# A change to a kernel

A Trainium2 kernel in raw Bass. Each change is traced through the code before it is run; then its result is given, and at the end why.

## The inputs

From the reference program:

~~~python
kernel_name = 'mk_xattn_ffn_d4_seqx_r8_908b7e'
~~~

The reference program's inputs, by name, type and shape:

~~~text
x: float32 [4, 256, 128]
ctx_1024: float32 [4, 256, 128]
itok_BxS_0_7: int32 [4, 256]
itok_BxS_0_4092: int32 [4, 256]
mask_1x1xSxS2_bk1: bool [1, 1, 256, 256]
mask_BxS2_bf1: bool [4, 256]
L0_xattn_w_q: float32 [128, 1024]
L0_xattn_w_k: float32 [128, 1024]
L0_xattn_w_v: float32 [128, 1024]
L0_xattn_w_o: float32 [1024, 128]
L0_ffn_wqkv: float32 [2, 128, 1536]
L0_ffn_q_scale: float32 [2, 64]
L0_ffn_k_scale: float32 [2, 64]
L0_ffn_wo: float32 [2, 512, 128]
L0_ffn_ln_g: float32 [2, 128]
L0_ffn_ln_b: float32 [2, 128]
L0_ffn_w1: float32 [2, 128, 682]
L0_ffn_b1: float32 [2, 682]
L0_ffn_w2: float32 [2, 341, 128]
L0_ffn_b2: float32 [2, 128]
L1_xattn_g_x: float32 [128]
L1_xattn_b_x: float32 [128]
L1_xattn_g_l: float32 [128]
L1_xattn_b_l: float32 [128]
L1_xattn_Wq: float32 [128, 1024]
L1_xattn_Wkv: float32 [128, 2048]
L1_xattn_Wout: float32 [1024, 128]
L1_xattn_g_o: float32 [128]
L1_xattn_b_o: float32 [128]
L1_ffn_router_w: float32 [8, 128]
L1_ffn_w_fc: float32 [8, 512, 128]
L1_ffn_w_proj: float32 [8, 128, 512]
L1_ffn_shared_fc: float32 [512, 128]
L1_ffn_shared_proj: float32 [128, 512]
L2_xattn_Wqj: float32 [128, 128]
L2_xattn_Wkj: float32 [128, 128]
L2_xattn_Wvj: float32 [128, 128]
L2_xattn_Wqi: float32 [128, 128]
L2_xattn_Wki: float32 [128, 128]
L2_xattn_Wvi: float32 [128, 128]
L2_xattn_Wout: float32 [128, 128]
L2_xattn_gain: float32 []
L2_xattn_council_weights: float32 [2]
L2_ffn_router_w: float32 [4, 128]
L2_ffn_rn_g: float32 [128]
L2_ffn_rn_b: float32 [128]
L2_ffn_w1: float32 [4, 128, 256]
L2_ffn_ln_g: float32 [4, 256]
L2_ffn_ln_b: float32 [4, 256]
L2_ffn_w2: float32 [4, 256, 128]
L2_ffn_on_g: float32 [128]
L2_ffn_on_b: float32 [128]
L3_ffn_attn_nw: float32 [128]
L3_ffn_attn_nb: float32 [128]
L3_ffn_wg: float32 [128, 8]
L3_ffn_inter_w: float32 [8, 128, 512]
L3_ffn_inter_b: float32 [8, 512]
L3_ffn_output_w: float32 [8, 512, 128]
L3_ffn_output_b: float32 [8, 128]
L3_ffn_res_inter_w: float32 [128, 512]
L3_ffn_res_inter_b: float32 [512]
L3_ffn_res_output_w: float32 [512, 128]
L3_ffn_res_output_b: float32 [128]
L3_ffn_res_coef: float32 [128, 2]
~~~

## The kernel

This version passes the check below. Parts that the changes do not touch are left out, as marked.

~~~python
import numpy as np
import concourse.bass as bass
from concourse import mybir
from contextlib import ExitStack
F32 = mybir.dt.float32
BF16 = mybir.dt.bfloat16
I32 = mybir.dt.int32
U32 = mybir.dt.uint32
U8 = mybir.dt.uint8
ALU = mybir.AluOpType
ACT = mybir.ActivationFunctionType
AX = mybir.AxisListType
B, S, D = 4, 256, 128
P = 128
NT = S // P
T = B * NT
LB = 2
LT = LB * NT
DH = 64
H16, H8 = 16, 8
BANK = 512
HID = 341
HC = [(0, 128), (128, 128), (256, HID - 256)]
NE1, FF = 8, 512
NE2, H2 = 4, 256
# ... lines 26 to 31 stand in the diff
LN_EXP = "natural_log_exp_and_others"
def linker(engine, sem):
    count = [0]
# ... lines 35 to 39 left out
class Net:
# ... lines 41 to 43 left out
    def sb(self, name, shape, dt=F32):
        return self.es.enter_context(self.nc.sbuf_tensor(name, shape, dt))
    def sem(self, name):
        return self.es.enter_context(self.nc.semaphore(name))
    def signals(self, n):
        return self.pool[:n]
# ... lines 50 to 53 left out
        last = nc.vector.bn_stats(net.stats[:, t, :], rows(t))
    link(last)
    for t in range(n):
        last = nc.vector.bn_aggr(net.mv[:, t, :], net.stats[:, t, :])
# ... lines 58 to 63 left out
def dve_rsqrt(nc, dve, link, net, n, seed_ready, k, out, factor=1.0):
# ... lines 65 to 71 left out
        last = nc.vector.tensor_scalar(out(t), rows(t), net.mv[:, t, 0:1], net.rstd[:, t:t + 1],
                                       ALU.subtract, ALU.mult)
    return last
def empty_projections(nc, engine, copy, net, outs, banks, which, tile_ready, emptied, first=0):
# ... lines 76 to 86 left out
        self.blocks, self.products, at = [], [], 0
# ... lines 88 to 97 left out
class PairAttention:
    CHUNK = 256
    LAG = 3
    def __init__(self, net, pairs, sems, banks):
        self.net, self.pairs, self.N = net, pairs, len(pairs)
        self.score_bank, self.turn_bank, self.out_bank = banks
        (self.scores_ready, self.masked, self.exped, self.inverted, self.normed, self.turned, self.act_copied,
         self.dve_copied, self.pv_done, self.out_copied) = sems
# ... lines 106 to 119 left out
    def pe_scores(self, nc, pe, s):
        kind, where = self.pairs[s]
# ... lines 122 to 132 left out
    def pe_turn(self, nc, pe, u):
        net, kind = self.net, self.pairs[u // 2][0]
# ... lines 135 to 141 left out
        net, (kind, where) = self.net, self.pairs[s]
# ... lines 143 to 146 left out
        for k, at, n, q in kind.products:
# ... lines 148 to 166 left out
    def act(self, nc, act, between, first, steps, before_out):
        net = self.net
        for s in range(first, steps):
            if self.has(s):
                kind = self.pairs[s][0]
# ... lines 172 to 181 left out
            if self.has(p):
                before_out(p)
                act.wait_ge(self.pv_done, self.count(p))
                kind, where = self.pairs[p]
# ... lines 186 to 191 left out
        net, width = self.net, self.pairs[u // 2][0].width
# ... lines 193 to 197 left out
        net, ns = self.net, self.pairs[u // 2][0].ns
# ... lines 199 to 202 left out
    def dve(self, nc, dve, between, first, steps):
        net = self.net
        for s in range(first, steps):
            if self.has(s - 1):
                self.dve_invert(nc, dve, 2 * s - 1)
            if self.has(s):
                kind, where = self.pairs[s]
# ... lines 210 to 227 left out
    def pool(self, nc, pool, between, first, steps):
        net = self.net
        for s in range(first, steps):
            for part, u in ((0, 2 * s - 1), (2, 2 * s)):
                if self.has(u // 2):
                    pool.wait_ge(self.inverted, self.units(u))
                    kind = self.pairs[u // 2][0]
# ... lines 235 to 241 left out
    def __init__(self, net, at, var_ready, seed_ready, eps=1e-5):
        self.net, self.var_ready, self.seed_ready, self.eps = net, var_ready, seed_ready, eps
        self.tiles, self.scratch = slice(at, at + NT), slice(32 + at, 32 + at + NT)
    def stats(self, nc, link, rows):
        net, at = self.net, self.tiles.start
# ... lines 247 to 254 left out
        net, c = self.net, self.scratch
# ... lines 256 to 259 left out
        net, c, at = self.net, self.scratch, self.tiles.start
# ... lines 261 to 269 left out
class FirstCross:
    HP, RING, PV, OUT, QK = H16 // 2, 4, 4, 5, 6
    N = B * HP
    LAST = HP + 3
    LEAD = 5
    def __init__(self, net, sems):
        self.net, self.m = net, net.cross0
# ... lines 277 to 280 left out
        kind = Kind([(0, 0, S), (1, 0, S)], lambda p: net.mask0,
# ... lines 282 to 296 left out
        net, m, w = self.net, self.m, self.net.w0
# ... lines 298 to 337 left out
        net, m = self.net, self.m
# ... lines 339 to 359 left out
        net, m = self.net, self.m
# ... lines 361 to 408 left out
class LocalLayers:
    SLOTS, HP = 2 * B, H8 // 2
    N = SLOTS * HP
    MLP, FRONT = 5, 6
    def __init__(self, net, sems):
        self.net, self.m = net, net.local
# ... lines 415 to 421 left out
        kind = Kind([(0, 0, P), (1, P // 2, S)], lambda at: net.band,
# ... lines 423 to 440 left out
        for step, at, piece in table:
# ... lines 442 to 445 left out
        net, m, FRONT, MLP, half = self.net, self.m, self.FRONT, self.MLP, self.half
# ... lines 447 to 469 left out
                last = nc.tensor.matmul(net.ps[:, FRONT + part, :], m["hT"][:, i % 2, t * P:(t + 1) * P],
                                        self.weights(i)["qkv"][:, part * BANK:(part + 1) * BANK], start=True, stop=True)
# ... lines 472 to 477 left out
                nc.tensor.matmul(net.ps[:, FRONT + t, :], m["hT"][:, i % 2, t * P:(t + 1) * P], self.weights(i)["qkv"][:, 2 * BANK:3 * BANK],
                                 start=True, stop=True).then_inc(self.v_ready, 1)
# ... lines 480 to 530 left out
                    last = nc.tensor.matmul(net.ps[:, MLP, t * P:(t + 1) * P], m["hid"][0:cn, c, t * P:(t + 1) * P],
                                            self.weights(i)["w2"][0:cn, c, :], start=c == 0, stop=c == len(HC) - 1)
# ... lines 533 to 546 left out
        net, m, FRONT, MLP = self.net, self.m, self.FRONT, self.MLP
# ... lines 548 to 594 left out
        net, m = self.net, self.m
# ... lines 596 to 616 left out
    def dve(self, nc, dve, link, before):
        net, m, FRONT, MLP, half = self.net, self.m, self.FRONT, self.MLP, self.half
# ... lines 619 to 628 left out
            nc.vector.tensor_copy(m["hT"][half, i % 2, 1:S], net.ps[half, FRONT + 1, 0:S - 1]).then_inc(self.zT_ready, 1)
# ... lines 630 to 649 left out
        def norm_k(i, t):
            dve.wait_ge(self.added, NT * i + t + 1)
            k = m["rot"][:, t, BANK:2 * BANK].rearrange("p (h d) -> p h d", d=DH)
            nc.vector.tensor_tensor(k, k, self.rnorm(i)[:, t, H8:16].unsqueeze(2).to_broadcast([P, H8, DH]), ALU.mult).then_inc(self.rotated, 1)
# ... lines 654 to 685 left out
                nc.vector.scalar_tensor_tensor(m["hid"][0:cn, c, :], net.ps[0:cn, MLP + c, 0:S], net.col("L0_b1", 6 * self.layer(i) + c)[0:cn],
                                               m["gate"][0:cn, c, :], ALU.add, ALU.mult).then_inc(self.hidden_ready, 1)
# ... lines 688 to 704 left out
class Slots:
    def __init__(self, net, sems, first):
        (self.var_ready, self.seed_ready, self.rows_ready, self.copied, self.turned, self.columns_ready, self.logits_ready, self.exp_in,
         self.exp_out, self.mask_ready, self.places_ready, self.places_read, self.slots_ready) = sems
        self.net, self.m, self.r, self.first = net, net.late, net.small, first
        self.maps = net.late["maps"]
# ... lines 711 to 713 left out
    def tiles(self, b):
        return slice(b * NT, (b + 1) * NT)
# ... lines 716 to 718 left out
        return self.m["zx"][:, c, self.tiles(b), 0:D]
# ... lines 720 to 724 left out
        net = self.net
# ... lines 726 to 730 left out
        net = self.net
# ... lines 732 to 737 left out
        net, mask = self.net, self.r["mask"][:, self.tiles(b), :]
# ... lines 739 to 752 left out
    def act_exp(self, nc, act, b):
        act.wait_ge(self.exp_in, self.n(b))
        e = self.r["e"][:, self.tiles(b), 0:NE1]
        nc.scalar.activation(e, e, ACT.Exp).then_inc(self.exp_out, 1)
    def dve_constants(self, nc, link):
# ... lines 758 to 764 stand in the diff
                                     maps["full"].unsqueeze(1).to_broadcast([P, NE1, NE1]), ALU.add))
        link(nc.vector.tensor_tensor(maps["upto"], up.unsqueeze(2).to_broadcast([P, NE1, NE1]), up.unsqueeze(1).to_broadcast([P, NE1, NE1]),
# ... lines 767 to 773 left out
    def dve_compare(self, nc, dve, link, b, bank):
        r, ts = self.r, self.tiles(b)
# ... lines 776 to 778 left out
        nc.vector.tensor_tensor(r["e"][:, ts, 0:NE1], logits, spread(r["mx"][:, ts], NE1), ALU.subtract).then_inc(self.exp_in, 1)
    def dve_shares(self, nc, dve, link, b):
        r, ts = self.r, self.tiles(b)
# ... lines 782 to 789 left out
    def dve_choose(self, nc, link, b):
        r, ts = self.r, self.tiles(b)
# ... lines 792 to 799 left out
    def dve_mark(self, nc, link, b):
        net, r, ts = self.net, self.r, self.tiles(b)
        eq = r["eq"][:, :, ts, 0:NE1]
        iota = net.iota[:, 0:NE1].unsqueeze(1).to_broadcast([P, NT, NE1])
        for c in range(2):
# ... lines 805 to 815 stand in the diff
        link(nc.vector.tensor_tensor(r["place"][:, ts, :], net.ps[:, bank, 0:NT * NE1].rearrange("p (t e) -> p t e", t=NT),
                                     base.unsqueeze(1).to_broadcast([P, NT, NE1]), ALU.add))
        nc.vector.tensor_tensor(base, base, net.ps[:, bank, NT * NE1:(NT + 1) * NE1], ALU.add).then_inc(self.places_read, 1)
    def dve_slots(self, nc, link, b):
        r, ts, slot = self.r, self.tiles(b), self.maps["slot"]
# ... lines 821 to 823 left out
        for c in range(2):
            last = nc.vector.reduce_sum(slot[:, c, ts], r["eq"][:, c, ts, :], AX.X)
# ... lines 826 to 832 stand in the diff
                                     in_=self.m["zx"][:, c, b * NT + t, :], in_offset=None).then_inc(self.net.scattered, 16)
class SecondCross:
    HP, RING, OUT, KQ, V = H16 // 2, 4, 5, 6, 7
    HEADS = B * HP
    N = HEADS * NT
    PER = HP * NT
    LAST = PER + 4
# ... lines 840 to 842 left out
    LATE = (1, 3)
    TURN, LOGITS, PLACES = 4, 6, 10
    def __init__(self, net, sems, slots):
        self.net, self.m, self.slots = net, net.cross1, slots
        (self.k_ready, self.k_copied, self.q_ready, self.q_copied, self.v_ready, self.v_copied, self.o_ready, self.z_copied, self.z_var,
         self.z_seed, self.x_var, self.x_seed, self.biased, self.hn_ready, self.kv_turned, self.kv_copied) = sems
# ... lines 849 to 862 left out
    def projections(self, s, part):
        found = []
        for h in range(self.HEADS):
            late = h in self.LATE
# ... lines 867 to 871 left out
    def copies(self, s, part):
        found = []
        for h in range(self.HEADS):
            late = h in self.LATE
# ... lines 876 to 893 left out
    def pe(self, nc, pe, attn, before, middle):
        net, m, w = self.net, self.m, self.net.w1
# ... lines 896 to 918 left out
        def project_q(h):
            b, hp = divmod(h, self.HP)
            pe.wait_ge(self.k_copied, h + 1)
            if h in self.LATE:
                pe.wait_ge(middle.hidden_ready, len(HC) * (middle.SLOTS - 1 + self.LATE.index(h)))
# ... lines 924 to 941 left out
        def project_out(p):
            h, t = divmod(p, NT)
            b, hp = divmod(h, self.HP)
            pe.wait_ge(attn.out_copied, before.N + middle.N + p + 1)
# ... lines 946 to 954 left out
        def between(s, part):
# ... lines 956 to 962 left out
            for piece, step in ((self.slots.pe_turn, self.TURN), (self.slots.pe_logits, self.LOGITS), (self.slots.pe_places, self.PLACES)):
                b = self.routed(s, step)
# ... lines 965 to 971 stand in the diff
                pe.wait_ge(self.k_copied, s // NT + 1)
                pe.wait_ge(self.q_copied, s // NT + 1)
# ... lines 974 to 977 left out
    def act(self, nc, act, link):
        net, m = self.net, self.m
        def copy_k(h):
            act.wait_ge(self.k_ready, h + 1)
            nc.scalar.copy(m["k"][:, h % self.RING, :], net.ps[:, self.KQ, :]).then_inc(self.k_copied, 1)
        def copy_q(h):
            act.wait_ge(self.q_ready, h + 1)
            nc.scalar.copy(m["q"][:, h % self.RING, :], net.ps[:, self.KQ, 0:S]).then_inc(self.q_copied, 1)
# ... lines 986 to 1018 left out
    def dve(self, nc, dve, link, before, middle):
        net, m = self.net, self.m
        def copy_v(h):
            dve.wait_ge(self.v_ready, h + 1)
            nc.vector.tensor_copy(m["v"][:, h % self.RING, :, :].rearrange("p t n -> p (t n)"), net.ps[:, self.V, :]).then_inc(self.v_copied, 1)
        def copy_output(b):
            dve.wait_ge(self.o_ready, b + 1)
            nc.vector.tensor_copy(self.z(b), net.ps[:, self.OUT, 0:S].rearrange("p (t d) -> p t d", d=D)).then_inc(self.z_copied, 1)
        def between(s, part):
# ... lines 1028 to 1053 left out
            if part == 2:
# ... lines 1055 to 1067 left out
                    slots.dve_choose(nc, link, self.routed(s, 8))
                if self.routed(s, 9) is not None:
                    slots.dve_mark(nc, link, self.routed(s, 9))
# ... lines 1071 to 1077 stand in the diff
    def pool(self, nc, pool, before):
        def between(s, part):
# ... lines 1080 to 1089 left out
def attention_layers(net):
    nc = net.nc
    sems = list(net.signals(87))
    def take(n):
        taken = sems[:n]
        del sems[:n]
# ... lines 1096 to 1120 left out
    with nc.Block() as block:
        @block.sync
        def _(sp):
# ... lines 1124 to 1130 stand in the diff
            sp.wait_ge(a.x_added, B)
            sp.dma_start(net.w1["o"], d["L1_xattn_Wout"].rearrange("(c p) n -> p c n", p=P)).then_inc(net.w1o_loaded, 16)
            sp.dma_start(net.router1[:], d["router1"]).then_inc(net.before_loaded, 16)
# ... lines 1134 to 1139 stand in the diff
            sp.dma_start(net.proj[:], d["proj"]).then_inc(net.w1f_loaded, 16)
            for name, tile in (("w2q", net.w2x["q"]), ("w2k", net.w2x["k"]), ("w2v", net.w2x["v"]), ("w2o", net.w2x["o"]),
# ... lines 1142 to 1169 left out
def dve_top2(nc, dve, link, net, logits, ne, probs, exp_in, exp_out, k, guard, comb, t0=0, n=T):
    r, ts = net.small, slice(t0, t0 + n)
# ... lines 1172 to 1180 left out
        last = nc.vector.max(top[:, t, :], probs[:, t, :])
    link(last)
    for t in range(n):
        last = nc.vector.max_index(idx[:, t, :], top[:, t, :], probs[:, t, :])
# ... lines 1185 to 1189 left out
    iota = net.iota[:, 0:ne].unsqueeze(1).to_broadcast([P, n, ne])
# ... lines 1191 to 1194 left out
        last = nc.vector.tensor_tensor(eq[:, c], eq[:, c], spread(w2[:, :, c], ne), ALU.mult)
# ... lines 1196 to 1202 left out
HT = BANK // P
def half_tiles(j):
    return slice(HT * j, HT * j + HT)
# ... lines 1206 to 1208 left out
def pe_turn_rows(nc, net, src, banks, turned, halves=range(T * P // BANK)):
    for j, bank in zip(halves, banks):
        for t in range(HT):
            last = nc.tensor.transpose(net.ps[:, bank, t * P:(t + 1) * P], src[:, HT * j + t, :], net.ident[:])
# ... lines 1213 to 1232 stand in the diff
        for c in cs:
            i = 4 * j + c
# ... lines 1235 to 1246 left out
    def pe_turn_tile(pe, i):
        pe.wait_ge(tile_loaded[i], 32)
# ... lines 1249 to 1254 stand in the diff
            fc = net.d["fc"].rearrange("p e f -> p (e f)")
            def address(values, i, most):
                return nc.values_load(values[0:1, i:i + 1], engines=(mybir.EngineType.SP,), min_val=0, max_val=most,
                                      skip_runtime_bounds_check_because="the block map holds no other values")
            def load_weights(i):
                weights = address(tile_weights, i, (NE1 - 1) * FF)
                if i >= RING:
                    sp.wait_ge(h_ready, i - RING + 1)
                sp.dma_start(wfi[:, i % RING, :], fc[:, bass.ds(weights, FF)]).then_inc(tile_loaded[i], 16)
# ... lines 1264 to 1267 left out
            for i in range(NS):
                first = address(tile_rows, i, NE1 * CAP1 + (NE1 - 1) * P)
# ... lines 1270 to 1276 stand in the diff
                for c in range(2):
                    sp.dma_start(yin[:, c, ts, :], returned[:, c, ts, :]).then_inc(net.back_loaded[j], 16)
            for j in range(halves):
                sp.wait_ge(net.back_loaded[j], 32)
        @block.tensor
        def _(pe):
# ... lines 1283 to 1300 left out
            pe.wait_ge(relu_ready, 4 * halves)
            for i in range(NS + 2):
                if i == 0:
                    pe_turn_tile(pe, 0)
                if i < NS:
                    weights = nc.tensor.value_load(tile_weights[0:1, i:i + 1], min_val=0, max_val=(NE1 - 1) * FF)
                    pe.wait_ge(zT_copied, i + 1)
                    if i >= 2:
                        pe.wait_ge(h_squared, i - 1)
# ... lines 1310 to 1312 left out
                    last.then_inc(h_ready, 1)
                if i + 1 < NS:
                    pe_turn_tile(pe, i + 1)
                if i >= 2:
                    v = i - 2
                    pe.wait_ge(h_squared, v + 1)
                    if v >= 2:
                        pe.wait_ge(y_copied, v - 1)
                    for c in range(4):
                        last = nc.tensor.matmul(net.ps[:, OUT + v % 2, 0:D], hT[:, v % 3, c * P:(c + 1) * P],
                                                proj[:, c * D:][:, bass.ds(held[v % 3], D)], start=c == 0, stop=c == 3)
# ... lines 1324 to 1329 stand in the diff
            def shared(j, cs):
                for c in cs:
                    i = 4 * j + c
                    act.wait_ge(fc_ready, i + 1)
                    nc.scalar.activation(relu[:, c, :], net.ps[:, c, :], ACT.Relu).then_inc(relu_ready, 1)
                    act.wait_ge(relu_ready, i + 1)
                    nc.scalar.activation(hid[:, j, c, :], relu[:, c, :], ACT.Square).then_inc(hid_ready, 1)
# ... lines 1337 to 1346 left out
            nc.scalar.activation(folded[:, 0:2 * D], net.ps[:, FOLD, 0:2 * D], ACT.Copy, scale=D ** -0.5).then_inc(net.folded, 1)
# ... lines 1348 to 1350 left out
            for i in range(NS + 2):
                if i < NS:
                    act.wait_ge(h_ready, i + 1)
                    if i < 4:
                        act.wait_ge(hid_ready, 4 * halves)
                    else:
                        act.wait_ge(h_squared, i - 3)
                    nc.scalar.activation(relu[:, i % 4, :], net.ps[:, i % 2, :], ACT.Relu).then_inc(h_relu, 1)
                if i >= 2:
                    v = i - 2
                    act.wait_ge(y_ready, v + 1)
                    nc.scalar.activation(ys[:, v, :], net.ps[:, OUT + v % 2, 0:D], ACT.Copy, scale=tiles[:, v, D:D + 1]).then_inc(y_copied, 1)
        @block.gpsimd
        def _(pool):
# ... lines 1365 to 1371 left out
            nc.gpsimd.tensor_scalar(at[:, 1, :], at[:, 0, :], float(-(WIN - 1)), float(S - 1), ALU.max, ALU.min).then_inc(index_ready, 1)
# ... lines 1373 to 1378 left out
            nc.gpsimd.tensor_copy(index, at[:, 2, :]).then_inc(index_ready, 1)
            pool.wait_ge(index_ready, 4)
# ... lines 1381 to 1392 stand in the diff
            dve.wait_ge(net.windows_loaded, 16 * T)
            link(nc.vector.tensor_copy(rel[:], windows[:, :, WIN * D].bitcast(I32)))
# ... lines 1395 to 1404 left out
        def _(dve):
            link = linker(dve, dve_link)
            def blocks():
                a, b, n_blocks, ends, jump = (maps[k] for k in ("square", "cover", "blocks", "ends", "jump"))
                link(nc.vector.tensor_tensor(a, maps["base"].unsqueeze(2).to_broadcast([P, NE1, NE1]), maps["limit"], ALU.is_gt))
                link(nc.vector.reduce_sum(n_blocks, a, AX.X))
                link(nc.vector.tensor_tensor(a, maps["upto"], n_blocks.unsqueeze(1).to_broadcast([P, NE1, NE1]), ALU.mult))
# ... lines 1412 to 1416 left out
                link(nc.vector.tensor_tensor(b, b, jump.unsqueeze(1).to_broadcast([P, NS, NE1]), ALU.mult))
                link(nc.vector.reduce_sum(maps["rows"], b, AX.X))
                link(nc.vector.tensor_tensor(maps["rows"], maps["rows"], maps["step"], ALU.add))
# ... lines 1420 to 1425 stand in the diff
            link(nc.vector.tensor_tensor(z, z, net.row("L1_g_o", 0).unsqueeze(1).to_broadcast([P, NT, D]), ALU.mult))
            slots.dve_add_rows(nc, link, LAST)
            slots.dve_norm_rows(nc, dve, link, LAST)
            slots.dve_compare(nc, dve, link, LAST, ROUTE)
# ... lines 1430 to 1436 stand in the diff
            blocks()
            for j in range(halves):
                dve.wait_ge(proj_ready, j + 1)
                x = net.x_all[:, half_tiles(j), :]
                nc.vector.tensor_tensor(x, net.ps[:, SHARED[j], :].rearrange("p (t d) -> p t d", d=D), x, ALU.add).then_inc(added, 1)
            for k in range(NS + 1):
                if k < NS:
                    dve.wait_ge(zT_turned, k + 1)
                    if k >= 2:
                        dve.wait_ge(h_ready, k - 1)
                    nc.vector.tensor_copy(zTi[:, k % 2, :], net.ps[:, 5 + k % 2, 0:P]).then_inc(zT_copied, 1)
                if k >= 1:
                    i = k - 1
                    dve.wait_ge(h_relu, i + 1)
# ... lines 1451 to 1464 stand in the diff
    (dve_link, act_link, var_ready, seed_ready, rows_ready, turned, zT_ready, queries_ready, dots_done, exp_in, exp_out, weights_ready,
     first_mixed, mixed, mix_turned, mix_copied, out_ready) = net.signals(17)
    m = net.late
    z, zT, windows, folded, junk, mix, mixT = (m[n] for n in ("z", "zT", "windows", "folded", "junk", "mix", "mixT"))
    s6, vals, r, rel = net.s6, net.vals, net.small, net.relation
    halves = T // HT
    row = lambda t, k: windows[:, t, k * D:(k + 1) * D]
    query = lambda t, a: net.ps[:, t // 2, (t % 2 * 2 + a) * D:(t % 2 * 2 + a + 1) * D]
    with nc.Block() as block:
# ... lines 1474 to 1513 left out
        def _(act):
            link = linker(act, act_link)
            for j in range(halves):
                act_rsqrt_seed(nc, act, link, net, HT, var_ready, j + 1, seed_ready)
                act.wait_ge(turned, j + 1)
                nc.scalar.copy(zT[:, j * BANK:(j + 1) * BANK], net.ps[:, 4 + j, :]).then_inc(zT_ready, 1)
# ... lines 1520 to 1532 left out
        def _(dve):
# ... lines 1534 to 1541 left out
            def softmax(j, step):
                ts = slice(HT * j, HT * (j + 1))
# ... lines 1544 to 1547 left out
                if step == 0:
                    dve.wait_ge(dots_done, HT * (j + 1))
# ... lines 1550 to 1559 left out
                elif step == 4:
                    nc.vector.tensor_tensor(flat, flat, spread(mx, WIN), ALU.subtract).then_inc(exp_in, 1)
# ... lines 1562 to 1566 left out
                else:
                    nc.vector.tensor_tensor(flat, flat, spread(sm, WIN), ALU.mult).then_inc(weights_ready, 1)
# ... lines 1569 to 1598 left out
def layer2_experts(net):
# ... lines 1600 to 1603 left out
    z, hn, zT, hnT, hid, hidT, sums = (m[n] for n in ("z", "hn", "zT", "hnT", "hid_rows", "hidT", "sums"))
    comb = net.comb[:, :, 0:NE2]
    halves = T * P // BANK
    cut = lambda t, e: hid[:, t, e * H2:(e + 1) * H2]
    mine = {e: [(t, k) for t in range(T) for k in range(NE2) if (k < 2 or k == 2 and t % 2 == 1) == (e == "dve")] for e in ("dve", "act")}
    jobs = [(j, c) for j in range(halves) for c in range(2 * NE2)]
    with nc.Block() as block:
# ... lines 1611 to 1701 left out
        def _(dve):
# ... lines 1703 to 1730 left out
            for n in range(halves * NE2):
# ... lines 1732 to 1741 left out
                if e == NE2 - 1:
                    ts = slice(HT * j, HT * j + HT)
# ... lines 1744 to 1749 left out
def layer3_attention(net):
# ... lines 1751 to 1757 left out
    z, zT, probs, probsT = m["z"], m["zT"], m["probs3"], m["probsT3"]
    units = [(b, t) for b in range(B) for t in range(NT)]
    halves = T * P // BANK
# ... lines 1761 to 1833 left out
def layer3_experts(net, out):
# ... lines 1835 to 1840 left out
    at, start = {}, 0
    for name, n in dict(hot=T * NE3 * CAP, take=NE3 * T * P, a=T * D, aT=T * P, z=T * D, res=4 * T * P, sent=NE3 * CAP,
                        eo=NE3 * D, inter=2 * 4 * CAP, slots=T * P, diag=T * P).items():
        at[name] = net.arena[:, start:start + n]
# ... lines 1845 to 1853 left out
    iota, before, gate_w = net.w2f["in"], net.before, net.gate_w
# ... lines 1855 to 1863 left out
    with nc.Block() as block:
# ... lines 1865 to 1980 left out
                nc.gpsimd.tensor_scalar(take[:, e, :], at["slots"], net.col("L3_slot", e), None, ALU.is_equal).then_inc(take_ready, 1)
        @block.vector
        def _(dve):
# ... lines 1984 to 2014 left out
            nc.vector.tensor_tensor(r["mask"][:], net.iota[:, 0:NE3].unsqueeze(1).to_broadcast([P, T, NE3]), spread(idxf[:, :, 0], NE3),
                                    ALU.is_equal).then_inc(mask_ready, 1)
            dve.wait_ge(places_ready, 1)
            link(nc.vector.tensor_tensor(r["place"][:], net.ps[:, 3, 0:T * NE3].rearrange("p (t e) -> p t e", t=T), r["mask"][:], ALU.mult))
            loc, slot = mx[:, 0:T], mx[:, T:2 * T]
# ... lines 2020 to 2028 left out
            for t in range(T):
                nc.vector.tensor_scalar(hot[:, t, :], iota[:], slot[:, t:t + 1], None, ALU.is_equal).then_inc(hot_ready, 1)
# ... lines 2031 to 2054 left out
def start(net):
    nc, d, m = net.nc, net.d, net.first
    dve_link, act_link, loaded, ctx_loaded, mask_loaded, var_ready, seed_ready, rows_ready, turned, mask_ready, mask_spread = net.signals(11)
    halves = T * P // BANK
    with nc.Block() as block:
        @block.sync
        def _(sp):
            sp.dma_start(net.x_all, d["x"].rearrange("b (t p) d -> p (b t) d", p=P)).then_inc(loaded, 16)
            sp.dma_start(net.ident[:], d["ident"]).then_inc(loaded, 16)
            sp.dma_start(m["mask0_w"].rearrange("p (t k) -> p t k", t=NT), d["mask0"].rearrange("(t p) k -> p t k", p=P)).then_inc(loaded, 16)
            sp.dma_start(m["kmask_w"], d["kmask"].rearrange("b k -> (b k)").unsqueeze(0)).then_inc(mask_loaded, 16)
# ... lines 2066 to 2074 left out
            sp.dma_start(net.iota[:], d["iota"][:, 0:S]).then_inc(net.tables_loaded, 16)
            sp.dma_start(net.cols[:], d["cols"]).then_inc(net.tables_loaded, 16)
            sp.dma_start(net.rows[:], d["rows"]).then_inc(net.tables_loaded, 16)
            for table, name in ((net.cos_t, "cos"), (net.sin_t, "sin")):
                sp.dma_start(table[:, 0, :, :, :], d[name]).then_inc(net.tables_loaded, 16)
# ... lines 2080 to 2098 left out
        def _(dve):
            link = linker(dve, dve_link)
# ... lines 2101 to 2106 stand in the diff
            nc.vector.memset(net.small["p4"][:], -1.0)
            dve.wait_ge(loaded, 48)
            dve_norm_rows(nc, dve, link, net, rows_of(net.x_all), rows_of(m["z"]), T, 1e-5, var_ready, seed_ready, 1).then_inc(rows_ready, 1)
# ... lines 2110 to 2116 left out
def carve(region, sizes):
    at, start = {}, 0
    for name, size in sizes.items():
        assert start + size <= region.shape[1], (name, start + size, region.shape[1])
        at[name] = region[:, start:start + size]
        start += size
    return at
def program(nc, d, out):
    es = ExitStack()
    with es:
        net = Net(nc, es)
        net.d = d
        sb, sem = net.sb, net.sem
# ... lines 2130 to 2134 left out
        net.arena = arena
        at = carve(arena[:, 0:n_weights], weights)
        cut = lambda ap, c: ap.rearrange("p (c n) -> p c n", c=c)
        net.wf = [dict(qkv=at[f"wf_qkv{l}"], o=cut(at[f"wf_o{l}"], 4), w1=at[f"wf_1{l}"], w2=cut(at[f"wf_2{l}"], 3)) for l in range(2)]
        net.w1 = dict(q=at["w1q"], kv=at["w1kv"], o=cut(at["w1o"], 8))
        w0_region, work = arena[:, n_weights:n_weights + W0], arena[:, n_weights + W0:n_weights + W0 + WORK]
        w0 = carve(w0_region, dict(q=1024, k=1024, v=1024))
        net.w0 = dict(q=w0["q"], k=w0["k"], v=w0["v"], o=cut(at["w1o"], 8))
        att = carve(work, dict(probs=4 * BANK, probsT=4 * BANK, qT=8 * S, kT=16 * S, v=4096))
        net.probs, net.probsT = cut(att["probs"], 4), cut(att["probsT"], 4)
        first = carve(att["v"][:, 2048:4096], dict(zT=T * P, band=NT * S, causal=NT * S))
        net.zT_all = cut(first["zT"], B)
        net.first = dict(z=cut(att["probs"][:, 0:T * D], T), band=first["band"], causal=first["causal"],
                         mask0_w=att["probsT"][:, 0:NT * S // 4].bitcast(I32), kmask=cut(att["qT"][0:1, 0:1024].bitcast(BF16), B),
                         kmask_w=att["qT"][0:1, 1024:1024 + B * S // 4].bitcast(I32))
        net.ctx_all = cut(w0_region[:, 0:T * D], T)
        both = sb("experts", [P, 2 * (NE1 + 1) * FF])
        experts = carve(both[:], dict(fc=(NE1 + 1) * FF, proj=(NE1 + 1) * 4 * D))
        net.fc, net.proj = cut(experts["fc"], NE1 + 1), experts["proj"].rearrange("p (e c d) -> p e c d", e=NE1 + 1, c=4)
        early = carve(both[:], dict(sin=NT * 2 * BANK, squares=NT * 2 * BANK, spare=2 * NT * 2 * BANK, cn=T * D))
        net.cn_all = cut(early["cn"], T)
        net.kv_in = sb("kv_in", [P, 2, 2 * S])
        net.kmask_all = sb("kmask_all", [P, B, 2 * S], BF16)
        cross = carve(early["spare"], dict(qk=4 * 2 * S, v=4 * NT * P, out=4 * S))
        net.cross0 = dict(qk=cut(cross["qk"], 4), v=cross["v"].rearrange("p (r t n) -> p r t n", r=4, t=NT), out=cut(cross["out"], 4))
        halves = carve(w0_region, dict(kT0=4 * S, v0=NT * BANK, kT1=4 * S, v1=NT * BANK))
        local = {**carve(att["kT"], dict(qk=NT * 2 * BANK, out=4 * S, hn=NT * D, hnT=S, hT=2 * S)),
                 **carve(att["v"], dict(rot=NT * 2 * BANK, gate=3 * S, hid=3 * S))}
        net.local = dict(qT=att["qT"].rearrange("p (i c n) -> p i c n", i=2, c=4), kT=[cut(halves[f"kT{i}"], 4) for i in range(2)],
# ... lines 2164 to 2166 left out
                         sin=cut(early["sin"], NT), squares=cut(early["squares"], NT))
        rings = carve(arena[:, 0:n_weights], dict(q=4 * S, out=4 * S))
        rows = carve(local["hT"], dict(z=NT * D, hn=NT * D))
# ... lines 2170 to 2191 stand in the diff
                        windows=cut(l2_front["windows"], T), index=l2_front["index"].bitcast(U32), folded=l2_front["folded"],
                        mix=l2_front["mix"].rearrange("p (t a n) -> p t a n", t=T, a=2),
                        mixT=l2_front["mixT"].rearrange("p (t a n) -> p t a n", t=T, a=2), junk=cut(l2_back["junk"], 2 * WIN * T),
# ... lines 2195 to 2226 left out
        net.w1_loaded, net.w1_count = sem("w1_loaded"), 16 * 2
        net.w1o_loaded, net.ctx_loaded = sem("w1o_loaded"), sem("ctx_loaded")
# ... lines 2229 to 2236 stand in the diff
        net.w3_res, net.w3_gate, net.w3_experts = sem("w3_res"), sem("w3_gate"), sem("w3_experts")
        start(net)
# ... lines 2239 to 2244 left out
def rotary_tables():
# ... lines 2246 to 2248 left out
    base = (half + 0.4 * DH) / (1.4 * DH)
# ... lines 2250 to 2322 left out
~~~

## The check

Each version is built for the chip and then run in the instruction-level simulator with its race detector on. The run must end, and the outputs must be finite and agree with the reference within bounds. A version can fail by a data race, a semaphore race, a deadlock, NaN or inf, wrong values, a read of memory that it has not written, or a refusal by the build. The simulator fills memory that was never written with NaN and refuses most reads of bytes that still belong to an earlier tile.

## Change 1, to the kernel above

~~~diff
--- before.py
+++ after.py
@@ -26,6 +26,7 @@
 WIN = 3
 CAP1 = B * S
 NS = (2 * B * S + NE1 * (P - 1)) // P
+ROW1 = D + 3
 STARTS = S + WIN - 1
 NE3, CAP = 8, B * S // 8
 MASKED = -1.0e30
@@ -758,7 +759,10 @@
         net, maps = self.net, self.maps
         up, first_row = net.iota[:, 0:NE1], net.col("L3_slot", 0)
         link(nc.vector.tensor_scalar(maps["step"], net.iota[:, 0:NS], float(P), first_row, ALU.mult, ALU.add))
-        nc.vector.tensor_copy(maps["homes"], maps["step"][:, 0:2 * T])
+        zx, step = self.m["zx"], maps["step"]
+        nc.vector.tensor_copy(zx[:, :, :, D + 1].bitcast(U32), step[:, 0:2 * T].rearrange("p (c t) -> p c t", c=2))
+        for c in range(2):
+            nc.vector.tensor_copy(zx[:, c, :, D + 2], step[:, 0:T])
         link(nc.vector.tensor_scalar(maps["base"], up, float(CAP1), None, ALU.mult))
         link(nc.vector.tensor_scalar(maps["full"], up, float(P), None, ALU.mult))
         link(nc.vector.tensor_tensor(maps["limit"], maps["base"].unsqueeze(2).to_broadcast([P, NE1, NE1]),
@@ -805,11 +809,10 @@
             last = nc.vector.tensor_tensor(eq[:, c], iota, spread(r["idxf"][:, ts, c], NE1), ALU.is_equal)
         link(last)
         nc.vector.tensor_tensor(r["mask"][:, ts, :], eq[:, 0], eq[:, 1], ALU.add).then_inc(self.mask_ready, 1)
-    def dve_label(self, nc, b):
-        r, ts, zx, homes = self.r, self.tiles(b), self.m["zx"], self.maps["homes"]
+    def dve_weigh(self, nc, b):
+        r, ts, zx = self.r, self.tiles(b), self.m["zx"]
         for c in range(2):
             nc.vector.tensor_tensor(zx[:, c, ts, D], r["top"][:, ts, c], r["sm"][:, ts], ALU.mult)
-            nc.vector.tensor_copy(zx[:, c, ts, D + 1].bitcast(U32), homes[:, c * T + b * NT:c * T + (b + 1) * NT])
     def dve_place(self, nc, dve, link, b, bank):
         net, r, ts, base = self.net, self.r, self.tiles(b), self.maps["base"]
         dve.wait_ge(self.places_ready, self.n(b))
@@ -826,7 +829,7 @@
         link(last)
         nc.vector.tensor_copy(self.m["slots"][:, :, ts], slot[:, :, ts]).then_inc(self.slots_ready, 1)
     def pool_scatter(self, nc, pool, b, t, c):
-        pool.wait_ge(self.net.table_ready, 16)
+        pool.wait_ge(self.net.table_ready, 32)
         pool.wait_ge(self.slots_ready, self.n(b))
         pool.wait_ge(self.copied, self.n(b))
         nc.gpsimd.indirect_dma_start(out=self.net.table, out_offset=bass.IndirectOffsetOnAxis(ap=self.m["slots"][:, c, b * NT + t:b * NT + t + 1], axis=0),
@@ -965,7 +968,7 @@
                 if part == 1 and b is not None:
                     pe.wait_ge(self.v_copied, self.v_issued)
                     if step == self.LOGITS:
-                        pe.wait_ge(net.before_loaded, 32)
+                        pe.wait_ge(net.before_loaded, 48)
                     piece(nc, pe, b, self.V)
         def before_scores(s):
             if s % NT == 0:
@@ -1071,7 +1074,7 @@
                 b = self.routed(s, self.PLACES)
                 if b is not None:
                     slots.dve_place(nc, dve, link, b, self.V)
-                    slots.dve_label(nc, b)
+                    slots.dve_weigh(nc, b)
                 if self.routed(s, 11) is not None:
                     slots.dve_slots(nc, link, self.routed(s, 11))
         return between
@@ -1124,7 +1127,8 @@
             d, m = net.d, net
             sp.wait_ge(net.wf_loaded, net.wf_count)
             n = net.table.shape[0] // P
-            sp.dma_start(net.table.rearrange("(p n) w -> p n w", p=P), net.blank[:].unsqueeze(1).to_broadcast([P, n, D + 2])).then_inc(net.table_ready, 16)
+            sp.dma_start(net.table.rearrange("(p n) w -> p n w", p=P), net.blank[:].unsqueeze(1).to_broadcast([P, n, ROW1])).then_inc(net.table_ready, 16)
+            sp.dma_start(net.back.rearrange("(p n) d -> p n d", p=P), net.blank[:, 0:D].unsqueeze(1).to_broadcast([P, 2 * T, D])).then_inc(net.table_ready, 16)
             load_local_weights(net, sp, 1)
             sp.dma_start(net.w1["q"], d["L1_xattn_Wq"]).then_inc(net.w1_loaded, 16)
             sp.dma_start(net.w1["kv"], d["L1_xattn_Wkv"]).then_inc(net.w1_loaded, 16)
@@ -1134,6 +1138,7 @@
             sp.dma_start(net.ptr_i[:].rearrange("p (b t) -> p b t", b=B), d["ptr"].rearrange("b p t -> p b t")).then_inc(net.ptr_loaded, 16)
             sp.wait_ge(c.kv_turned, 2)
             sp.dma_start(net.late["before1"], d["before"]).then_inc(net.before_loaded, 16)
+            sp.dma_start(net.late["tokens"], d["iota"]).then_inc(net.before_loaded, 16)
             sp.wait_ge(c.kv_turned, B)
             sp.dma_start(net.ctx_all[:], d["ctx"].rearrange("b (t p) d -> p (b t) d", p=P)).then_inc(net.ctx_loaded, 16)
             sp.dma_start(net.fc[:], d["fc"]).then_inc(net.w1f_loaded, 16)
@@ -1213,20 +1218,20 @@
         last.then_inc(turned, 1)
 def layer1_experts(net):
     nc = net.nc
-    sems = list(net.signals(34 + NS))
+    sems = list(net.signals(35 + NS))
     (dve_link, act_link, z_var, z_seed, fc_ready, relu_ready, hid_ready, proj_ready, added, index_ready, folded_in, rel_link, map_ready,
-     zT_turned, zT_copied, h_ready, h_relu, h_squared, y_ready, y_copied) = sems[:20]
-    slots, tile_loaded = Slots(net, sems[20:33], B - 1), sems[33:33 + NS]
+     zT_turned, zT_copied, h_ready, h_relu, h_squared, y_ready, y_copied, marked, combined) = sems[:22]
+    slots, tile_loaded = Slots(net, sems[22:35], B - 1), sems[35:35 + NS]
     m = net.late
     zT, relu, hid = m["zT"], m["relu"], m["hid"]
     windows, index, folded = m["windows"], m["index"], m["folded"]
     tiles, ys, yin = m["tiles"], m["ys"], m["yin"]
     tile_rows, tile_weights, maps = m["tile_rows"], m["tile_weights"], m["maps"]
-    zTi, hT, wfi = m["zTi"], m["hT"], m["wfi"]
+    zTi, hT, wfi, marks = m["zTi"], m["hT"], m["wfi"], m["marks"]
     halves = T * P // BANK
     proj = net.proj.rearrange("p e c d -> p (e c d)")
-    FOLD, ROUTE, SHARED, OUT, RING, AHEAD = 5, 6, (4, 7), 2, 8, 4
-    LAST = B - 1
+    FOLD, ROUTE, SHARED, OUT, RING, AHEAD, LATE = 5, 6, (4, 7), 2, 8, 4, 4
+    LAST, EARLY = B - 1, NS - LATE
     r = net.small
     z_norm = RowNorm(net, 16, z_var, z_seed)
     def pe_shared(pe, j, cs):
@@ -1249,6 +1254,20 @@
         if i >= 2:
             pe.wait_ge(zT_copied, i - 1)
         nc.tensor.transpose(net.ps[:, 5 + i % 2, 0:P], tiles[:, i, 0:D], net.ident[:]).then_inc(zT_turned, 1)
+    def pe_combine(pe, v):
+        pe.wait_ge(marked, v - EARLY + 1)
+        pe.wait_ge(y_copied, v + 1)
+        if v == EARLY:
+            pe.wait_ge(added, halves)
+        for j in range(halves):
+            for t in range(HT):
+                at = (HT * j + t) * P
+                last = nc.tensor.matmul(net.ps[:, SHARED[j], t * D:(t + 1) * D], marks[v % 3][:, at:at + P], ys[:, v, :],
+                                        start=v == EARLY and t == 0, stop=v == NS - 1 and t == HT - 1)
+            if v == NS - 1:
+                last.then_inc(combined, 1)
+        if v < NS - 1:
+            last.then_inc(combined, 1)
     with nc.Block() as block:
         @block.sync
         def _(sp):
@@ -1270,7 +1289,7 @@
                 sp.dma_start(tiles[:, i, :], net.table[bass.ds(first, P), :]).then_inc(tile_loaded[i], 16)
                 if 1 <= i < NS - AHEAD + 1:
                     load_weights(i + AHEAD - 1)
-            sp.wait_ge(net.returned, 16 * NS)
+            sp.wait_ge(net.returned, 16 * EARLY)
             returned = net.back.rearrange("(c t p) d -> p c t d", p=P, c=2)
             for j in range(halves):
                 ts = half_tiles(j)
@@ -1324,6 +1343,10 @@
                     last.then_inc(y_ready, 1)
                 if i < NS:
                     held[i % 3] = weights
+                if i - 3 >= EARLY:
+                    pe_combine(pe, i - 3)
+            for v in range(NS - 1, NS):
+                pe_combine(pe, v)
         @block.scalar
         def _(act):
             link = linker(act, act_link)
@@ -1381,12 +1404,12 @@
             for t in range(T):
                 nc.gpsimd.indirect_dma_start(out=windows[:, t, :], out_offset=None, in_=net.d["windows"],
                                              in_offset=bass.IndirectOffsetOnAxis(ap=index[:, t:t + 1], axis=0)).then_inc(net.windows_loaded, 16)
-            for i in range(NS):
+            for i in range(EARLY):
                 pool.wait_ge(tile_loaded[i], 32)
                 pool.wait_ge(y_copied, i + 1)
                 nc.gpsimd.indirect_dma_start(out=net.back, out_offset=bass.IndirectOffsetOnAxis(ap=tiles[:, i, D + 1:D + 2].bitcast(U32), axis=0),
                                              in_=ys[:, i, :], in_offset=None, bounds_check=2 * T * P - 1, oob_is_err=False).then_inc(net.returned, 16)
-            pool.wait_ge(net.returned, 16 * NS)
+            pool.wait_ge(net.returned, 16 * EARLY)
         def relations(dve):
             link = linker(dve, rel_link)
             rel, eq, w = r["rel"], r["is"], net.relation
@@ -1420,6 +1443,11 @@
                 nc.vector.tensor_copy(tile_rows, maps["rows"][0:1, :])
                 link(nc.vector.tensor_scalar(maps["expert"], maps["expert"], float(NE1 - 1), float(FF), ALU.min, ALU.mult))
                 nc.vector.tensor_copy(tile_weights, maps["expert"][0:1, :]).then_inc(map_ready, 1)
+            def mark(dve, v):
+                dve.wait_ge(tile_loaded[v], 32)
+                if v - 3 >= EARLY:
+                    dve.wait_ge(combined, v - 3 - EARLY + 1)
+                nc.vector.tensor_scalar(marks[v % 3], m["tokens"], tiles[:, v, D + 2:D + 3], None, ALU.is_equal).then_inc(marked, 1)
             z = slots.attended(LAST)
             z_norm.stats(nc, link, z)
             link(z_norm.rows(nc, dve, link, 1, z, z))
@@ -1430,7 +1458,7 @@
             slots.dve_shares(nc, dve, link, LAST)
             slots.dve_choose(nc, link, LAST)
             slots.dve_mark(nc, link, LAST)
-            slots.dve_label(nc, LAST)
+            slots.dve_weigh(nc, LAST)
             slots.dve_place(nc, dve, link, LAST, ROUTE)
             slots.dve_slots(nc, link, LAST)
             dve.wait_ge(slots.places_read, 1)
@@ -1451,14 +1479,22 @@
                     if i >= 3:
                         dve.wait_ge(y_ready, i - 2)
                     nc.vector.scalar_tensor_tensor(hT[:, i % 3, :], net.ps[:, i % 2, :], 0.0, relu[:, i % 4, :], ALU.max, ALU.mult).then_inc(h_squared, 1)
+                v = EARLY + k - (NS - LATE - 2)
+                if EARLY <= v < min(NS, EARLY + 3):
+                    mark(dve, v)
+            for v in range(EARLY + 3, NS):
+                mark(dve, v)
             relations(dve)
-            dve.wait_ge(added, halves)
             for j in range(halves):
                 ts = half_tiles(j)
                 x = net.x_all[:, ts, :]
                 dve.wait_ge(net.back_loaded[j], 32)
                 for c in range(2):
                     link(nc.vector.tensor_tensor(x, x, yin[:, c, ts, :], ALU.add))
+            for j in range(halves):
+                x = net.x_all[:, half_tiles(j), :]
+                dve.wait_ge(combined, LATE + j)
+                nc.vector.tensor_tensor(x, net.ps[:, SHARED[j], :].rearrange("p (t d) -> p t d", d=D), x, ALU.add)
     net.end_phase()
 def layer2_attention(net):
     nc = net.nc
@@ -2101,6 +2137,7 @@
             nc.vector.memset(net.z_padded[:, 0:NT, :], 0.0)
             nc.vector.memset(net.blank[:, 0:D + 1], 0.0)
             nc.vector.memset(net.blank[:, D + 1:D + 2].bitcast(U32), 2 * CAP1 * 2)
+            nc.vector.memset(net.blank[:, D + 2:D + 3], -1.0)
             nc.vector.memset(net.ones[:], 1.0)
             nc.vector.memset(net.ssq[:, :, :, 1], 1e-24)
             nc.vector.memset(net.ones_b[:], 1.0)
@@ -2170,22 +2207,23 @@
         net.cross1 = dict(k=cut(local["rot"], 4), v=local["qk"].rearrange("p (r t n) -> p r t n", r=4, t=4), q=cut(rings["q"], 4),
                           out=cut(rings["out"], 4), z=cut(rows["z"], NT), hn=cut(rows["hn"], NT))
         front, back = arena[:, 0:n_weights], arena[:, n_weights + T * D:n_weights + W0 + WORK]
-        l1 = carve(back, dict(z=T * D, zT=T * P, relu=4 * BANK, hid=8 * BANK, zTi=2 * P, hT=3 * FF, wfi=8 * FF, ys=NS * D))
+        l1 = carve(back, dict(tokens=T * P, zT=T * P, relu=4 * BANK, hid=8 * BANK, zTi=2 * P, hT=3 * FF, wfi=8 * FF, ys=NS * D))
         l2_front = carve(front, dict(windows=T * (WIN * D + 1), index=T, folded=4 * D, mix=2 * T * D, mixT=2 * T * P))
-        l1_front = carve(front[:, T * (WIN * D + 1) + T + 4 * D:], dict(zx=2 * T * (D + 2), before=P, slots=2 * T, home=2 * T, base=NE1, full=NE1, limit=NE1 * NE1,
-                                                                      step=NS, upto=NE1 * NE1, slot=2 * T, tiles=NS * (D + 2), tile_rows=NS,
+        l1_front = carve(front[:, T * (WIN * D + 1) + T + 4 * D:], dict(zx=2 * T * ROW1, before=P, slots=2 * T, base=NE1, full=NE1, limit=NE1 * NE1,
+                                                                      step=NS, upto=NE1 * NE1, slot=2 * T, tiles=NS * ROW1, tile_rows=NS,
                                                                       tile_weights=NS, square=NE1 * NE1, cover=NS * NE1, blocks=NE1,
                                                                       ends=NE1, jump=NE1, expert=NS, rows=NS))
         l2_back = carve(back, dict(z=T * D, zT=T * P, junk=2 * WIN * T * D))
         f2 = carve(back, dict(z=T * D, zT=T * P, hn=T * D, hnT=T * P, sums=T * D, hidT=8 * T * P))
         l3 = carve(front, dict(probs=B * 3 * P, probsT=B * 3 * P))
-        net.late = dict(z=cut(l1["z"], T), zT=l1["zT"], relu=cut(l1["relu"], 4), hid=l1["hid"].rearrange("p (a m s) -> p a m s", a=2, m=4),
+        net.late = dict(z=cut(l1["tokens"], T), tokens=l1["tokens"], zT=l1["zT"], relu=cut(l1["relu"], 4), hid=l1["hid"].rearrange("p (a m s) -> p a m s", a=2, m=4),
                         zTi=cut(l1["zTi"], 2), hT=cut(l1["hT"], 3), wfi=cut(l1["wfi"], 8), ys=cut(l1["ys"], NS),
+                        marks=[l1["hid"][:, 2 * T * D:3 * T * D], l1["hid"][:, 3 * T * D:4 * T * D], l1["zT"]],
                         yin=l1["hid"][:, 0:2 * T * D].rearrange("p (c t d) -> p c t d", c=2, t=T),
                         zx=l1_front["zx"].rearrange("p (c t w) -> p c t w", c=2, t=T), tiles=cut(l1_front["tiles"], NS), before1=l1_front["before"],
                         slots=cut(l1_front["slots"].bitcast(U32), 2), tile_rows=l1_front["tile_rows"][0:1].bitcast(I32),
                         tile_weights=l1_front["tile_weights"][0:1].bitcast(I32),
-                        maps=dict(homes=l1_front["home"], base=l1_front["base"], full=l1_front["full"], limit=cut(l1_front["limit"], NE1), step=l1_front["step"],
+                        maps=dict(base=l1_front["base"], full=l1_front["full"], limit=cut(l1_front["limit"], NE1), step=l1_front["step"],
                                   upto=cut(l1_front["upto"], NE1), slot=cut(l1_front["slot"], 2), square=cut(l1_front["square"], NE1),
                                   cover=cut(l1_front["cover"], NS), blocks=l1_front["blocks"], ends=l1_front["ends"], jump=l1_front["jump"],
                                   expert=l1_front["expert"], rows=l1_front["rows"]),
@@ -2229,8 +2267,8 @@
         net.w1f_loaded, net.w1f_count = sem("w1f_loaded"), 16 * 2
         net.before_loaded, net.ptr_loaded = sem("before_loaded"), sem("ptr_loaded")
         net.w2_loaded, net.w2_count = sem("w2_loaded"), 16 * 7
-        net.blank = sb("blank", [P, D + 2])
-        net.table = nc.dram_tensor("slot_table", ((NE1 * CAP1 + NE1 * P), D + 2), F32, kind="Internal").ap()
+        net.blank = sb("blank", [P, ROW1])
+        net.table = nc.dram_tensor("slot_table", ((NE1 * CAP1 + NE1 * P), ROW1), F32, kind="Internal").ap()
         net.back = nc.dram_tensor("slot_returns", (2 * T * P, D), F32, kind="Internal").ap()
         net.table_ready, net.scattered, net.returned, net.back_loaded = sem("table_ready"), sem("scattered"), sem("returned"), [sem(f"back_loaded{j}") for j in range(2)]
         net.windows_loaded, net.folded = sem("windows_loaded"), sem("folded")
~~~

### Trace

1. The hunks in order.
- `ROW1 = D + 3` = 131.
- `dve_constants` drops `homes`. It writes zx column D+1 (U32 homes) and column D+2 (token number) for all tiles.
- `dve_label` becomes `dve_weigh`, which writes only column D.
- `pool_scatter` waits `table_ready` 32. PE waits `before_loaded` 48.
- SP fills `table` at width 131 and zero-fills `back`, both on `table_ready`. It loads `late["tokens"]` from `d["iota"]`.
- `layer1_experts` has 35+NS signals, with `marked` and `combined` new, and sets LATE=4, EARLY=19.
- `pe_combine` writes banks 4 and 7. The return scatter covers tiles 0..18, and SP waits for those.
- `mark` writes `marks`. The DVE tail drops `wait added` and adds the PSUM result last.
- `blank` gets a third tail column. The carve changes z to tokens, zx and tiles to ROW1, and drops home. `marks` aliases hid and zT.

2. Constants. NS = (2048+1016)//128 = 23, T = 8 and EARLY = 19. The signals unpack as 13 names up to `map_ready`, 7 more to `y_copied`, then 2, which is 22. `sems[22:35]` is 13 for Slots, and `sems[35:58]` is 23. The pool already gives 87 to another phase, so 58 fits.

3. Carve. zx goes from 2*8*130 = 2080 to 2096 and `home` (16) goes away. `before` and `slots` shift by 16, and `base` onward keeps its offset. The front part starts at 3600, so zx is 3600..5696, before ..5824, slots ..5840, base ..5848, full ..5856, limit ..5920, step ..5943, upto ..6007, slot ..6023, tiles (23*131 = 3013) ..9036, and the rest adds 341 to reach 9377. The front weights, from their shapes (2*3114 + 1024 + 2048 + 1024), come to 10324 if nothing else is carved. It fits. In `back`, tokens has z's size, so nothing moves.

4. Early writes to zx. Do columns D+1 and D+2 land on weights still being read? `dve_constants` already writes `step`, `limit` and `upto` at 5856..6007. With layer 0's and layer 1's weights in sequence, those bytes lie in layer 1's `w2`, which the last MLP matmuls of the local layers read. zx lies in the qkv, o and w1 part of the same layer, which PE reads earlier. The exact weight order and the call site are left out. Under the order that `net.wf` names, anything safe for `step` covers zx, since PE matmuls complete in program order. `step` is linked before the copies read it. The scatter sees the columns through `slots_ready`, a later DVE increment.

5. Values. `step[t] = 128*t + p`. Column D+1 is c*1024 + t*128 + p, the old home. Column D+2 uses `step[:, 0:T]`, the token number. `dve_weigh` touches only D. The rows written to zx are `0:D`, so they do not clobber the tail. The 3-D view of `step[:, 0:2*T]` matches [P,2,8], and 16 ≤ 23.

6. Table and back. Table rows are 9216, so n = 72 per partition. `back` has 2048 rows, so 16 = 2*T per partition. Both fills read `blank`, memset in `start`: zeros, 4096, then -1.0. The wait for 32 is the full sum of both DMAs. The Pool queue passes it before any return scatter, so the zero fill cannot overwrite returned rows.

7. Tokens. Is `d["iota"]` 1024 wide? `start` takes only `[:, 0:S]` of it. Layer 3 compares an `iota` tile into `hot[:, t, :]` of NE3*CAP = 1024 columns, which fits a 1024-wide table. Its load is left out. The destination is arena n_weights+1024..2048, which is local `v0`. The last even local slot (6) reads it. The DMA waits `kv_turned` 2, as `before1` does, and `before1` already overwrites local MLP weights that slot 7 needs later than slot 6's attention. cross1's k, v, z and hn lie in the work region, q and out at the front, and ctx_all ends at n_weights+1024. No printed line writes late `z` in this phase. `before_loaded` sums router1, before1 and tokens: 48, matching the wait.

8. `mark` schedule. v = 19 + k - 17 = k + 2. k=17 gives 19, k=18 gives 20, k=19 gives 21, and v=22 comes after the loop. Can `tile_loaded[19]` be late enough to block? SP reaches tile 19 after `load_weights(21)`, which needs `h_ready` 14. Tiles 20 to 22 need at most `load_weights(22)`, so 15. At k=17 the DVE has already seen h_ready 16. No cycle.

9. PE combine. i=22, 23, 24 give v=19, 20, 21, then v=22 after the loop. v=19 needs marked 1, y_copied 20 (ACT i=21) and added 2. ACT i=21 needs h_ready 22 and y_ready 20, both issued by PE at i=21. At i=24 v=21 needs y_copied 22, from ACT i=23. The last needs y_copied 23 and marked 4. mark 22 waits combined ≥ 1, from v=19. DVE k=23 needs y_ready 21, which PE issues at i=22 before the combine. All closes.

10. `combined` counts 1, 2, 3 for v=19..21, then 4 for j=0 and 5 for j=1. The DVE waits LATE+j = 4 and 5. Matches.

11. Marks buffers. 19→1, 20→2 (zT), 21→0, 22→1 again, guarded by combined 1. Slices 0 and 1 are hid columns 2048..4095, and yin holds 0..2047, so they are disjoint. The shared expert's reads of hid and zT precede `proj_ready`, which the DVE waited for both halves before k=0. SP's yin load follows `returned` 304, so y_copied 19, also after them.

12. PSUM. Banks 4 and 7 held the shared result, which PE reuses after `added` 2. Other banks in the loop are 0,1 / 2,3 / 5,6, so there is no collision. `start` holds only for v=19, t=0. The PSUM page says that this clears the whole bank's bits, so t=1..3 without it overwrite and later v accumulate. marks is [slot, token], so lhsT.T @ ys gives [token, D]. Correct shape and sums.

13. Double counting? Unused tiles among 19..22 would now add if they repeated rows. With every expert passed, a row start that skips all experts' unused space is 8192 + (i - total)*128. `most` is 8192 + 7*128, and at least 16 blocks are used, so i - total ≤ 6. Those rows are blank: token -1, weight 0, home 4096 out of bounds. The jump formula is left out, but this bound agrees with the table's extra NE1*P rows. Tokens are either returned (tiles 0..18) or combined (19..22), and `back` is zero elsewhere.

14. Dropped `wait added` on the DVE. The x adds carry `added`, and the yin add reads x. mark 22 waits `combined` 1, which PE raises only after `added` 2, so order holds by that chain. The yin adds are linked before the final PSUM add. That last add has no link, and only `end_phase` follows. Its body is left out, and as a phase end it has to order every engine. The add reads one PSUM and one SBUF tensor, which is legal.

15. Weighing. No printed line fails. The riskiest access is the mark buffer reuse together with the x chain, both closed by `dve.wait_ge(combined, v - 3 - EARLY + 1)`. The left-out places (`dve_constants` call site, iota width) leave a small residue of doubt. Forecast: the version passes.

Verdict before the run: it passes the check (chance of passing: 82 in 100).

### Result

The version passed the check. It also gave the right result on a Trainium2 chip.

## Why change 1 passed

A near version failed with a semaphore race:

~~~text
SemaphoreRace: PE (I-3603) waits for semaphore $194 before_loaded >= 32, which can be met by SP (I-205) (incremented it to 16), SP (I-208) (incremented it to 32) and also by SP (I-208) (incremented it to 32), SP (I-209) (incremented it to 48): on hardware the wait may pass after either.
~~~

From that version to this one:

~~~diff
--- before.py
+++ after.py
@@ -969,5 +969,5 @@
                     pe.wait_ge(self.v_copied, self.v_issued)
                     if step == self.LOGITS:
-                        pe.wait_ge(net.before_loaded, 32)
+                        pe.wait_ge(net.before_loaded, 48)
                     piece(nc, pe, b, self.V)
         def before_scores(s):
~~~

The change adds a third DMA on `before_loaded`. `router1`, `before1` and now `tokens` each add 16. PE's logits step must know that `router1` and `before1` have landed, so the place most easily broken is its wait.

The passing version keeps it right with `pe.wait_ge(net.before_loaded, 48)`, the full sum of everything issued on the semaphore. No two of the three DMAs can reach 48.

The near version differs only in that line, which still read 32. Its message lists SP increments to 16, 32 and 48 (I-205, I-208, I-209), which match those three DMAs in issue order. It says the wait for 32 can be met by I-205 together with I-208, or by I-208 together with I-209, which leaves I-205 (`router1`) out. The deciding rule is in the message, and the Trainium skill's DMA page agrees. DMAs in flight on one semaphore finish engine by engine without order across engines, so increments from `tokens` can fill the count while part of `router1` or `before1` is still missing. With no order among the three DMAs, only the full total proves that the data has landed. Before the change two DMAs made 32 that total, and this protected the same line there.

The same rule covers `table_ready`: two fills, and the wait raised to 32. What the near version computes on a chip was not run.

The trace in hindsight. The forecast was right. Step 7 decided it: "`before_loaded` sums router1, before1 and tokens: 48, matching the wait", though without saying what 32 would do. Step 6 applied the same rule to `table_ready`.

Step 3 is false in "the rest adds 341 to reach 9377": the fields after `tiles` sum to 364, reaching 9400, still below 10324. Its "`base` onward keeps its offset" holds only up to the start of `tiles`: `tiles` grows from 23*130 to 23*131, so the fields after it move by 23. Step 9 is false in "DVE k=23 needs y_ready 21, which PE issues at i=22": there i = 22 and the wait is `i - 2` = 20, raised at PE i=21.

Steps 4, 7, 13 and 14 rested partly on left-out lines: weight order and call site, the width of `iota`, the jump formula, the body of `end_phase`. The passing runs show no fault from them in the case run.

To carry over. When a change adds a DMA to a semaphore that already has a waiter, recount every increment that can be in flight at that wait and is not ordered after the increments it counts, and check that the wait asks for their full total, even if the waiter does not use the new data.
